# A change to a kernel

A Trainium2 kernel in raw Bass. Each change is traced through the code before it is run; then its result is given, and at the end why.

## The inputs

From the reference program:

~~~python
kernel_name = 'mk_seq_preln_d1_jaxref_r4_d73c2d'
_drawn_inputs = setup_inputs
def setup_inputs(seed: int=0):
    np.random.seed(seed)
    _w = jnp.asarray
    def _L0_attn_setup():
        import jax, jax.numpy as jnp
        import numpy as np
        D_MODEL = 256
        NUM_HEADS = 16
        B, S = (1, 1024)
        key = jax.random.key(seed)
        kx, kq, kk, kv, ko = jax.random.split(key, 5)
        std = (1.0 / D_MODEL) ** 0.5
        def trunc(k):
            return std * jax.random.truncated_normal(k, -3.0, 3.0, (D_MODEL, D_MODEL), dtype=jnp.float32)
        return {'x': jax.random.normal(kx, (B, S, D_MODEL), dtype=jnp.float32), 'W_Q': trunc(kq), 'W_K': trunc(kk), 'W_V': trunc(kv), 'W_O': trunc(ko)}
    _L0_attn_in = _L0_attn_setup()
    def _L0_ffn_setup():
        import jax, jax.numpy as jnp
        import numpy as np
        HIDDEN = 256
        MOE_FF = 128
        SHARED_FF = 704
        NUM_EXPERTS = 16
        TOP_K = 2
        NORM_TOPK = True
        key = jax.random.key(seed)
        ks = jax.random.split(key, 8)
        s = 0.02
        return {'layer_input': jax.random.normal(ks[0], (1, 512, HIDDEN), dtype=jnp.float32), 'gate_w': jax.random.normal(ks[1], (NUM_EXPERTS, HIDDEN), dtype=jnp.float32) * s, 'w_gate_up': jax.random.normal(ks[2], (NUM_EXPERTS, HIDDEN, 2 * MOE_FF), dtype=jnp.float32) * s, 'w_down': jax.random.normal(ks[3], (NUM_EXPERTS, MOE_FF, HIDDEN), dtype=jnp.float32) * s, 'shared_w_gate': jax.random.normal(ks[4], (SHARED_FF, HIDDEN), dtype=jnp.float32) * s, 'shared_w_up': jax.random.normal(ks[5], (SHARED_FF, HIDDEN), dtype=jnp.float32) * s, 'shared_w_down': jax.random.normal(ks[6], (HIDDEN, SHARED_FF), dtype=jnp.float32) * s, 'shared_gate_w': jax.random.normal(ks[7], (1, HIDDEN), dtype=jnp.float32) * s}
    _L0_ffn_in = _L0_ffn_setup()
    _d = {'L0_attn_x': _L0_attn_in['x'], 'L0_attn_W_Q': _L0_attn_in['W_Q'], 'L0_attn_W_K': _L0_attn_in['W_K'], 'L0_attn_W_V': _L0_attn_in['W_V'], 'L0_attn_W_O': _L0_attn_in['W_O'], 'L0_ffn_gate_w': _L0_ffn_in['gate_w'], 'L0_ffn_w_gate_up': _L0_ffn_in['w_gate_up'], 'L0_ffn_w_down': _L0_ffn_in['w_down'], 'L0_ffn_shared_w_gate': _L0_ffn_in['shared_w_gate'], 'L0_ffn_shared_w_up': _L0_ffn_in['shared_w_up'], 'L0_ffn_shared_w_down': _L0_ffn_in['shared_w_down'], 'L0_ffn_shared_gate_w': _L0_ffn_in['shared_gate_w']}
    _x0 = _d['L0_attn_x']
    _d['L0_attn_x'] = jax.random.normal(jax.random.fold_in(jax.random.key(seed), 1), (8, 512, 256), dtype=_x0.dtype)
    del _x0
    return _d
def setup_inputs(seed=0):
    import zlib
    import numpy as np
    out = dict(_drawn_inputs(seed))
    spreads = {}
    factors = {'L0_ffn_gate_w': 7.261,
     'L0_ffn_w_gate_up': 6.734,
     'L0_ffn_w_down': 6.73,
     'L0_ffn_shared_w_gate': 4.117,
     'L0_ffn_shared_w_up': 4.06,
     'L0_ffn_shared_w_down': 4.078,
     'L0_ffn_shared_gate_w': 8.0}
    for name, (base, spread) in spreads.items():
        noise = np.random.default_rng([zlib.crc32(name.encode()), seed]).standard_normal(out[name].shape)
        drawn = base * np.exp(spread * noise) if base else spread * noise
        out[name] = jnp.asarray(drawn.astype(out[name].dtype))
    for name, factor in factors.items():
        out[name] = (out[name] * factor).astype(out[name].dtype)
    return out
~~~

## The kernel

This version passes the check below. Parts that the changes do not touch are left out, as marked.

~~~python
import concourse.bass as bass
from concourse import mybir
from contextlib import ExitStack
P = 128
B, S, D = 8, 512, 256
H, DH = 16, 16
DK = D // P
TB = S // P
NT = B * TB
HU = 8
GH = 4
UNITS = H // HU
GROUPS = HU // GH
STRIP = P // GH
E = 16
# ... lines 16 to 51 left out
def steps_of(kind):
    before = kind in ("full", "eighth", "last")
    this = kind in ("first", "full", "eighth")
    after = kind in ("first", "full")
# ... lines 56 to 70 left out
    steps += only(before, ("x2T", 0), ("x2T", 1), ("L", 0), ("L", 1))
# ... lines 72 to 75 left out
class Work:
    def __init__(self, it, kind):
        self.steps, self.kind = steps_of(kind), kind
# ... lines 79 to 81 left out
    def amount(steps, what):
# ... lines 83 to 86 left out
        if what == "chain":
# ... lines 88 to 91 left out
    def base(self, what):
        if self.kind == "start":
            return 0
        base = self.amount(steps_of("start"), what)
        if self.kind == "first":
            return base
        full, eighth = (self.amount(steps_of(k), what) for k in ("full", "eighth"))
        base += self.amount(steps_of("first"), what)
        if self.kind == "last":
            return base + (B - 2) * full + eighth
        return (self.it - 1) * full + base
    def before(self, what, kind, which):
        return self.base(what) + self.amount(self.steps[:self.steps.index((kind, which))], what)
    def upto(self, what, kind, which):
        return self.base(what) + self.amount(self.steps[:self.steps.index((kind, which)) + 1], what)
# ... lines 107 to 111 left out
    def needed(self, kind, which):
# ... lines 113 to 115 left out
        return [] if self.kind == "start" else [(e, self.base(e)) for e in ("act", "dve")]
assert Work.amount(steps_of("full"), "ready") % WORK_BANKS == 0
def is_number(value, *which):
    return isinstance(value, int) and value in which
class Chain:
    def __init__(self, engine, sem, base=0):
        self.engine, self.sem, self.base, self.n = engine, sem, base, 0
    def step(self, instruction):
        instruction.then_inc(self.sem, 1)
        self.n += 1
    def wait(self):
        self.engine.wait_ge(self.sem, self.base + self.n)
class Ticks(Chain):
# ... lines 129 to 131 left out
    def start(self, base):
        self.base, self.n = base, 0
    def tick(self):
        self.wait()
        self.step(self.tiny())
def exact_product(pe, out, stationary, moving, start, stop):
    (s_hi, s_lo), (m_hi, m_lo) = stationary, moving
# ... lines 139 to 145 stand in the diff
        return ctx.enter_context(nc.sbuf_tensor(name, shape, dt))
    def ps(name, shape):
        return ctx.enter_context(nc.psum_tensor(name, shape, f32))
    def sem(name):
        return ctx.enter_context(nc.semaphore(name))
    wstage = sb("wstage", [P, 4, DK, D], f32)
# ... lines 152 to 158 stand in the diff
    zeros = sb("zeros", [P, 4, D], f32)
    xb = sb("xb", [P, TB, D], f32)
    xn = sb("xn", [P, TB, D], f32)
    xT_hi = sb("xT_hi", [P, DK, S], f32r)
    xT_lo = sb("xT_lo", [P, DK, S], f32r)
    qk_sb = sb("qk_sb", [P, 2, 2, S], f32r)
    q_st = [sb(f"q_st{u}", [P, HU, S], f32r) for u in range(UNITS)]
    k_st = [sb(f"k_st{u}", [P, HU, S], f32r) for u in range(UNITS)]
# ... lines 167 to 169 left out
    max_row = [sb(f"max_row{u}", [HU, S], f32r) for u in range(UNITS)]
    o_raw = sb("o_raw", [P, 2, S], f32)
    inverse = sb("inverse", [P, TB, GH], f32)
    o_tok = sb("o_tok", [P, TB, D], f32)
    oT_hi, oT_lo = sb("oT_hi", [P, DK, S], f32r), sb("oT_lo", [P, DK, S], f32r)
    xres = sb("xres", [P, TB, D], f32)
    x1 = sb("x1", [P, TB, D], f32)
    xn2 = sb("xn2", [P, TB, D], f32)
    x2T = sb("x2T", [P, DK, S], f32)
# ... lines 179 to 183 left out
    ps_o = ps("ps_o", [P, S])
    ps_w = ps("ps_w", [P, WORK_BANKS, BANK])
    weights_in, gates_in = sem("weights_in"), sem("gates_in")
    stack_made = [sem(f"stack_made{u}") for u in range(UNITS)]
    zeros_made, weights_split = sem("zeros_made"), sem("weights_split")
# ... lines 189 to 201 left out
    dve_chain, pool_chain, dve_ticks, pool_ticks = (sem(n) for n in ("dve_chain", "pool_chain", "dve_ticks", "pool_ticks"))
    x_v = x.rearrange("b (t p) d -> b p t d", p=P)
    x1_v = x1_dram.rearrange("(b t p) d -> b p t d", b=B, p=P)
    xn2_v = xn2_dram.rearrange("(b t p) d -> b p t d", b=B, p=P)
# ... lines 206 to 210 left out
    def iterations(engine, body):
        body(0, "first")
        with engine.Fori(1, B - 1) as it:
            body(it, "full")
        body(B - 1, "eighth")
        body(B, "last")
    def has(kind):
        return kind in ("full", "eighth", "last"), kind != "last", kind in ("first", "full")
# ... lines 219 to 221 left out
    block = ctx.enter_context(nc.Block())
    @block.sync
    def _(sp):
        sp.dma_start(xb[:, :, :], batch(x_v, 0)).then_inc(x_in, 16)
        for n, w in enumerate((wq, wk, wv, wo)):
            sp.dma_start(wstage[:, n], w).then_inc(weights_in, 16)
        sp.dma_start(gates_sb[:, :, :], gates).then_inc(gates_in, 16)
        def stack_out_of_sbuf(w, u):
            sp.wait_ge(freed["dve"], w.freed("K", u)[1])
            for op in range(2):
                sp.dma_start(qk_dram[u, op], qk_sb[:, op].bitcast(f32)).then_inc(stack_out, 16)
# ... lines 233 to 246 left out
        def body(it, kind):
            w = Work(it, kind)
            before, this, after = has(kind)
# ... lines 250 to 259 left out
            if kind == "first":
                sp.wait_ge(zeros_made, 1)
                for n in range(MOE_TILES // 4):
                    sp.dma_start(xg_dram[n * 4:(n + 1) * 4].rearrange("t p d -> p t d"), zeros[:, :, :]).then_inc(zero_rows_out, 16)
            if before:
# ... lines 265 to 267 left out
                sp.dma_start(batch(xn2_v, it - 1), xn2[:, :, :]).then_inc(xn2_out, 16)
# ... lines 269 to 277 left out
        sp.wait_ge(x1_out, 16 * (B + 1))
        sp.wait_ge(xn2_out, 16 * (B + 1))
        sp.wait_ge(zero_rows_out, 16 * (MOE_TILES // 4))
    @block.gpsimd
    def _(pool):
# ... lines 283 to 291 left out
        first.wait()
        for m in (ident, ident16):
            first.step(pool.affine_select(out=m[:, :], in_=m[:, :], compare_op=ALU.not_equal, fill=1.0, base=0,
                                          pattern=[[-1, P]], channel_multiplier=1))
        first.step(pool.affine_select(out=mask16[:, :], in_=mask16[:, :], compare_op=ALU.is_ge, fill=NEG, base=0,
                                      pattern=[[-1, P]], channel_multiplier=1))
# ... lines 298 to 302 left out
        def layer_norm(n, source, target, base):
            chain = Chain(pool, pool_chain, base)
            mv = mean_var[n]
            chain.step(pool.tensor_scalar(out=rstd[n][:, :], in0=mv[:, :, 1], scalar1=EPS, scalar2=None, op0=ALU.add))
            chain.wait()
            chain.step(pool.tensor_tensor(out=rstd[n][:, :], in0=rstd[n][:, :], in1=minus_half[:, :], op=ALU.pow))
            chain.wait()
# ... lines 310 to 314 left out
        def masks(q, g):
            for p in range(PAIRS):
# ... lines 317 to 319 left out
                for first_col, step, number in [[(0, BANK, 2)], [(0, BANK, 2), (3 * P, BANK, 2)], [(0, 2 * P, 4)]][(p >= 2) + (p >= 4)]:
                    diagonal = v.rearrange("p (k n) -> p k n", n=step)[:, :, first_col:first_col + P]
                    last = pool.affine_select(out=diagonal, in_=diagonal, compare_op=ALU.is_ge, fill=0.0, base=0,
                                              pattern=[[0, number], [1, P]], channel_multiplier=-1)
                last.then_inc(mask_done, 1)
        LN_STEPS = 2
# ... lines 326 to 333 left out
        def body(it, kind):
            w = Work(it, kind)
            base = tiny + LN_STEPS if kind == "first" else tiny + 2 * LN_STEPS + (it - 1) * 2 * LN_STEPS
# ... lines 337 to 339 left out
            if kind == "last":
                base = base - LN_STEPS
                ticks.base -= LN_TICKS
            before, this, after = has(kind)
            if before:
                for g in range(GROUPS):
                    masks(2 * it - 1, g)
            if after:
                pool.wait_ge(work_ready, w.base("ready"))
                norm_x(it + 1, base)
                base = base + LN_STEPS
            if this:
                masks(2 * it, 0)
            if before:
                pool.wait_ge(moments_done[1], it)
                pool.wait_ge(xn2_out, 16 * it)
                pool.wait_ge(work_ready, w.base("ready"))
                ticks.tick()
                _, last = layer_norm(1, x1, xn2, base)
# ... lines 359 to 363 left out
    def _(act):
        def step(w, it, kind, which):
            if kind in EMPTIED_BY and kind not in ("max", "oT", "O", "L"):
                act.wait_ge(work_ready, w.upto("ready", kind, which))
                bank = ps_w[:, w.bank(kind, which), :]
            if kind == "xT":
                act.activation(xT_hi[:, which, :], bank, ACT.Copy).then_inc(hi_done, 1)
            elif kind == "Q":
                q = (it + 1) * UNITS if which == 0 and w.kind != "start" else it * UNITS + which
                if not is_number(q, 0):
                    act.wait_ge(stack_out, 32 * q)
                act.activation(qk_sb[:, 0, 0, :], bank, ACT.Copy, scale=SCALE).then_inc(hi_done, 1)
            elif kind == "K":
                act.activation(qk_sb[:, 1, 0, :], bank, ACT.Copy).then_inc(hi_done, 1)
            elif kind == "oTT":
                act.activation(oT_hi[:, which, :], bank, ACT.Copy).then_inc(hi_done, 1)
            elif kind == "mT":
                if w.kind != "first":
                    act.wait_ge(max_row_in[which], 16 * it)
                act.activation(max_row[which][:, :], bank[0:HU, :], ACT.Copy).then_inc(freed["act"], 1)
            elif kind == "V":
                act.activation(v_aug[:, 2 * which:2 * which + 2, :, 0:DH], bank.rearrange("p (t h d) -> p t h d", t=2, h=H), ACT.Copy)\
                   .then_inc(freed["act"], 1)
            elif kind == "x2T":
                act.activation(x2T[:, which, :], bank, ACT.Copy).then_inc(freed["act"], 1)
            elif kind == "S":
                u, g, p = which
                G = GROUPS * (2 * it - u) + g
                if p == 0 and not is_number(G, 0, 1):
                    act.wait_ge(pv_done, G - 1)
                act.wait_ge(scores_ready, PAIRS * G + p + 1)
                act.activation(probs[:, g, p * PAIR:(p + 1) * PAIR], ps_s[:, (PAIRS * g + p) % 2, :], ACT.Exp).then_inc(exp_done, 1)
            elif kind == "PV":
                G = group_of(it, which)
                act.wait_ge(pv_done, G + 1)
                if w.kind != "first":
                    act.wait_ge(work_ready, w.base("ready") if which in (1, 2) else w.upto("ready", "oT", {3: 1, 0: 2}[which]))
                act.activation(o_raw[:, which % 2, :], ps_o[:, :], ACT.Copy).then_inc(o_copied, 1)
        def body(it, kind):
            w = Work(it, kind)
            for name, which in w.steps:
                step(w, it, name, which)
        body(0, "start")
# ... lines 407 to 419 stand in the diff
            for t in range(TB):
                chain.step(dve.bn_stats(out=stats[n][:, t, :], in_=source[:, t, :]))
            chain.wait()
# ... lines 423 to 426 left out
            return chain.n
        def lower(w, kind, which, hi_part, lo_part, scale=1.0):
            dve.wait_ge(hi_done, w.upto("hi", kind, which))
            dve.scalar_tensor_tensor(out=lo_part, in0=ps_w[:, w.bank(kind, which), :], scalar=scale,
                                     in1=hi_part.bitcast(f32), op0=ALU.mult, op1=ALU.subtract).then_inc(freed["dve"], 1)
        def step(w, it, kind, which):
# ... lines 433 to 447 left out
                dve.tensor_reduce(out=neg_max[u][:, qt, h:h + len(heads)],
                                  in_=bank[:, 0:len(heads) * width].rearrange("p (h n) -> p h n", h=len(heads)),
                                  axis=AX.X, op=ALU.max, negate=True).then_inc(freed["dve"], 1)
# ... lines 451 to 457 stand in the diff
                dve.tensor_tensor(out=o_tok[:, :, head * DH:(head + GH) * DH].rearrange("p t (h d) -> p t h d", h=GH), in0=v[:, :, :, 0:DH],
                                  in1=inverse[:, :, :].unsqueeze(3).to_broadcast([P, TB, GH, DH]), op=ALU.mult).then_inc(freed["dve"], 1)
            elif kind == "O":
                if which == 0:
                    dve.wait_ge(xres_in, 16 * it)
                    dve.wait_ge(x1_out, 16 * it)
                    dve.wait_ge(xn2_out, 16 * it)
                dve.tensor_tensor(out=x1[:, 2 * which:2 * which + 2, :], in0=bank.rearrange("p (t d) -> p t d", t=2),
# ... lines 466 to 472 stand in the diff
                else:
                    dve.wait_ge(x_in, 16 if w.kind == "start" else 16 * (it + 2))
                    moments(0, xb, base)
            elif kind == "L":
                dve.tensor_copy(logits_all[:, bass.ds((it - 1) * TB + 2 * which, 2), :],
                                bank[:, 0:2 * LOGITS].rearrange("p (t e) -> p t e", t=2)).then_inc(freed["dve"], 1)
        def body(it, kind):
            w = Work(it, kind)
            for name, which in w.steps:
# ... lines 482 to 487 stand in the diff
            step(start, 0, name, which)
        dve.memset(k_st[1][ROW_M:P].bitcast(f32), 1.0).then_inc(stack_made[1], 1)
        iterations(dve, body)
    @block.tensor
    def _(pe):
# ... lines 493 to 496 left out
        def transposed(w, kind, k, source):
            out = bank_for(w, kind, k)
            for t in range(TB):
                last = pe.transpose(out[:, t * P:(t + 1) * P], source[:, t, k * P:(k + 1) * P], ident[:, :])
            last.then_inc(work_ready, 1)
        def project_qk(w, kind, u):
            out, n, cols = bank_for(w, kind, u), ("Q", "K").index(kind), slice(u * P, (u + 1) * P)
            for k in range(DK):
                last = exact_product(pe, out, (w_hi[:, n, k, cols], w_lo[:, n, k, cols]), (xT_hi[:, k, :], xT_lo[:, k, :]),
                                     start=k == 0, stop=k == DK - 1)
            last.then_inc(work_ready, 1)
        def project_tokens(w, kind, which, parts, n):
            out = bank_for(w, kind, which)
            for t in (2 * which, 2 * which + 1):
                for k in range(DK):
                    last = exact_product(pe, out[:, (t % 2) * D:(t % 2 + 1) * D], tuple(v[:, k, t * P:(t + 1) * P] for v in parts),
                                         (w_hi[:, n, k, :], w_lo[:, n, k, :]), start=k == 0, stop=k == DK - 1)
# ... lines 514 to 527 left out
        def score_pair(it, q, u, g, p):
# ... lines 529 to 531 left out
            if not is_number(n, 0, 1):
                pe.wait_ge(exp_done, n - 1)
            for hh in range(GH):
                for kt in range(TB):
                    pair, col, width = block_of(hh, kt)
                    if pair == p:
                        h = g * GH + hh
                        last = pe.matmul(ps_s[:, (PAIRS * g + p) % 2, col:col + width], k_st[u][0:ROWS_ALL, h, kt * P:(kt + 1) * P],
                                         q_st[u][0:ROWS_ALL, h, kt * P:S], start=True, stop=True)
            last.then_inc(scores_ready, 1)
        def p_v(q, u, g):
            G = GROUPS * q + g
            pe.wait_ge(mask_done, PAIRS * (G + 1))
            if not is_number(G, 0):
                pe.wait_ge(o_copied, G)
            for kt in range(TB):
                for hh in range(GH):
                    pair, col, width = block_of(hh, kt)
                    last = pe.matmul(ps_o[hh * STRIP:(hh + 1) * STRIP, kt * P:S], v_aug[:, kt, u * HU + g * GH + hh, :],
                                     probs[:, g, pair * PAIR + col:pair * PAIR + col + width], start=kt == 0, stop=kt == TB - 1)
            last.then_inc(pv_done, 1)
        def max_rows(w, u):
            out = bank_for(w, "mT", u)
            pe.wait_ge(freed["dve"], w.freed("max", (u, GROUPS - 1, len(MAX_JOBS) - 1))[1])
            for t in range(TB):
                last = pe.transpose(out[0:HU, t * P:(t + 1) * P], neg_max[u][:, t, :], ident[:, :])
            last.then_inc(work_ready, 1)
        def step(w, it, kind, which):
            if kind == "xT":
                if which == 0:
                    pe.wait_ge(xn_done, 1 if w.kind == "start" else it + 2)
                transposed(w, kind, which, xn)
# ... lines 564 to 567 left out
            elif kind == "S":
# ... lines 569 to 581 left out
            elif kind == "oT":
# ... lines 583 to 585 left out
                for t in range(TB):
                    last = pe.transpose(out[:, t * P:(t + 1) * P], o_raw[:, which % 2, t * P:(t + 1) * P], ident[:, :])
# ... lines 588 to 609 left out
        def body(it, kind):
            w = Work(it, kind)
            for name, which in w.steps:
                step(w, it, name, which)
        pe.wait_ge(pool_chain, POOL_CONSTS)
        pe.wait_ge(weights_split, 1)
# ... lines 616 to 619 left out
FT = (FF + P - 1) // P
FF_LAST = FF - (FT - 1) * P
F = 128
EW = DK * 2 * F + D
MOE_TILES = (2 * B * S + E * (P - 1)) // P
MOE_TILES += -MOE_TILES % 4
TILE_PAIRS = MOE_TILES // 2
# ... lines 627 to 633 stand in the diff
        return ctx.enter_context(nc.sbuf_tensor(name, shape, dt))
    def sem(name):
        return ctx.enter_context(nc.semaphore(name))
    iota_e, iota_t = sb("iota_e", [P, E]), sb("iota_t", [P, MOE_TILES])
    before, ones = sb("before", [P, P], bf16), sb("ones", [P, P], bf16)
# ... lines 639 to 641 left out
    hot = sb("hot", [P, 2, NT, E])
    both = sb("both", [P, NT, E], bf16)
    counts, incl, excl = sb("counts", [P, E, NT]), sb("incl", [P, E, NT]), sb("excl", [P, E, NT])
    one_col = sb("one_col", [P, E * NT])
    total, tiles_i, tiles = sb("total", [P, E]), sb("tiles_i", [P, E], i32), sb("tiles", [P, E])
    tiles_to, tiles_before, base = sb("tiles_to", [P, E]), sb("tiles_before", [P, E]), sb("base", [P, E])
    slot_of, slot_f = sb("slot_of", [P, NT, E]), sb("slot_f", [P, 2, NT])
    passed, expert_f = sb("passed", [P, MOE_TILES, E]), sb("expert_f", [P, MOE_TILES])
    ps_rank = ctx.enter_context(nc.psum_tensor("ps_rank", [P, NT, E], f32))
    ps_count = ctx.enter_context(nc.psum_tensor("ps_count", [P, NT, E], f32))
# ... lines 652 to 658 stand in the diff
        width = FF if src is shared_up else EW
        for first in range(0, src.shape[1], width):
            cols = slice(first, first + width)
            chunks.append((src[:, cols], hi[:, cols], lo[:, cols]))
# ... lines 663 to 672 stand in the diff
        pool.iota(iota_t[:, :], pattern=[[1, MOE_TILES]], base=0, channel_multiplier=0, allow_small_or_imprecise_dtypes=True).then_inc(consts_done, 1)
        pool.memset(one_col[:, :], 1.0).then_inc(consts_done, 1)
        pool.memset(ones[:, :], 1.0).then_inc(consts_done, 1)
        pool.memset(before[:, :], 1.0).then_inc(consts_raw, 1)
        pool.wait_ge(consts_raw, 1)
        pool.affine_select(out=before[:, :], in_=before[:, :], compare_op=ALU.is_gt, fill=0.0, base=0,
                           pattern=[[1, P]], channel_multiplier=-1).then_inc(consts_done, 1)
        for n, (_, hi, lo) in enumerate(chunks):
            pool.wait_ge(hi_done, n + 1)
            pool.tensor_tensor(out=lo, in0=stage[:, n % 2, 0:hi.shape[1]], in1=hi.bitcast(f32), op=ALU.subtract).then_inc(lo_done, 1)
    @block.scalar
    def _(act):
        for n, (_, hi, _) in enumerate(chunks):
# ... lines 686 to 689 left out
            act.activation(hi, stage[:, n % 2, 0:hi.shape[1]], ACT.Copy).then_inc(hi_done, 1)
    @block.tensor
    def _(pe):
# ... lines 693 to 695 left out
        pe.matmul(ps_rank[:, :, :].rearrange("p t e -> p (t e)"), before[:, :], flat, start=True, stop=True)
        pe.matmul(ps_count[:, :, :].rearrange("p t e -> p (t e)"), ones[:, :], flat, start=True, stop=True).then_inc(counts_ready, 1)
    @block.vector
    def _(dve):
        chain = Chain(dve, dve_steps)
        def do(instruction):
            chain.step(instruction)
            chain.wait()
        for t in range(NT):
            chain.step(dve.max(out=top[:, t, :], in_=logits_all[:, t, 0:E]))
        chain.wait()
        dve.tensor_tensor(out=args[:, 0, :], in0=top[:, :, 1], in1=top[:, :, 0], op=ALU.subtract).then_inc(args_ready, 1)
        dve.tensor_scalar(out=args[:, 1, :], in0=logits_all[:, :, E], scalar1=-1.0, scalar2=None, op0=ALU.mult).then_inc(args_ready, 1)
        for t in range(NT):
            chain.step(dve.max_index(out=index[:, t, :], in_max=top[:, t, :], in_values=logits_all[:, t, 0:E]))
        chain.wait()
        do(dve.tensor_copy(index_f[:, :, :], index[:, :, 0:2]))
        dve.wait_ge(consts_done, 5)
        for c in range(2):
            chain.step(dve.tensor_tensor(out=hot[:, c], in0=iota_e[:, :].unsqueeze(1).to_broadcast([P, NT, E]),
                                         in1=index_f[:, :, c].unsqueeze(2).to_broadcast([P, NT, E]), op=ALU.is_equal))
        chain.wait()
# ... lines 718 to 721 left out
        dve.tensor_copy(weight[:, 0, :], args[:, 0, :])
        dve.tensor_tensor(out=weight[:, 1, :], in0=exps[:, 0, :], in1=args[:, 0, :], op=ALU.mult)
        dve.tensor_copy(gate[:, :], args[:, 1, :])
# ... lines 725 to 728 left out
        do(dve.tensor_tensor(out=excl[:, :, :], in0=incl[:, :, :], in1=counts[:, :, :], op=ALU.subtract))
# ... lines 730 to 733 left out
        do(dve.tensor_tensor_scan(tiles_to[:, :], one_col[:, 0:E], tiles[:, :], 0.0, ALU.mult, ALU.add))
        do(dve.tensor_tensor(out=tiles_before[:, :], in0=tiles_to[:, :], in1=tiles[:, :], op=ALU.subtract))
        do(dve.scalar_tensor_tensor(out=base[:, :], in0=tiles_before[:, :], scalar=float(P), in1=excl[:, :, 0], op0=ALU.mult, op1=ALU.subtract))
        do(dve.tensor_tensor(out=excl[:, :, :], in0=excl[:, :, :], in1=base[:, :].unsqueeze(2).to_broadcast([P, E, NT]), op=ALU.add))
# ... lines 738 to 741 left out
        dve.tensor_copy(slots[:, :, :], slot_f[:, :, :])
        do(dve.tensor_tensor(out=passed[:, :, :], in0=iota_t[:, :].unsqueeze(2).to_broadcast([P, MOE_TILES, E]),
                             in1=tiles_to[:, :].unsqueeze(1).to_broadcast([P, MOE_TILES, E]), op=ALU.is_ge))
# ... lines 745 to 751 stand in the diff
        return ctx.enter_context(nc.sbuf_tensor(name, shape, dt))
    def sem(name):
# ... lines 754 to 761 stand in the diff
    h_hi, h_lo = sb("h_hi", [P, FT, S], f32r), sb("h_lo", [P, FT, S], f32r)
    xg, y_e = (v.rearrange("p (two t) d -> p two t d", two=2) for v in (xn[:, :, :], x1[:, :, :]))
    xgT_hi, xgT_lo = xT_hi, xT_lo
    hT_hi, hT_lo = (v[:, 0:2, 0:2 * P] for v in (h_hi, h_lo))
    silu_e, h_e = (v[:, :, 0:2 * F].rearrange("p two (t f) -> p two t f", t=2) for v in (silu, h))
    srow = sb("srow", [P, 2, TB, D])
# ... lines 768 to 774 stand in the diff
    up_ready, silu_done, h_done, h_hi_done, h_split = (sem(n) for n in ("up_ready", "silu_done", "h_done", "h_hi_done", "h_split"))
    down_ready, y_done = sem("down_ready"), sem("y_done")
    rows_in, scattered = [sem("rows_in0"), sem("rows_in1")], [sem("scattered0"), sem("scattered1")]
    moe_in, moe_out = [sem("moe_in0"), sem("moe_in1")], [sem("moe_out0"), sem("moe_out1")]
    m_xT, m_xT_hi, m_xT_split = sem("m_xT"), sem("m_xT_hi"), sem("m_xT_split")
    m_up, m_silu, m_h = sem("m_up"), sem("m_silu"), sem("m_h")
    m_hT, m_hT_hi, m_hT_split = sem("m_hT"), sem("m_hT_hi"), sem("m_hT_split")
# ... lines 782 to 785 left out
    x1_v, xn2_v, y1_v = rows(x1_dram), rows(xn2_dram), rows(y1_dram)
    out_v = out.rearrange("b (t p) d -> b p t d", p=P)
    xg_pairs, yg_pairs = (v.rearrange("(q t) p d -> q p t d", t=2) for v in (xg_dram, yg_dram))
    SCATTERS = 2 * TB * 16
    def item(view, n):
        return view[n] if isinstance(n, int) else view[bass.ds(n, 1)].squeeze(0)
    PER = E // HALF
# ... lines 793 to 811 left out
    block = ctx.enter_context(nc.Block())
    @block.sync
    def _(sp):
        def load_xn(b):
            sp.dma_start(xn[:, :, :], item(xn2_v, b)).then_inc(xn_in, 16)
        def load_x1(b):
            sp.wait_ge(x1_left, 16 * b)
            sp.dma_start(x1[:, :, :], item(x1_v, b)).then_inc(x1_in, 16)
        def load_next_xn(b, more):
            if more:
                sp.wait_ge(xT_ready, DK * (b + 1))
                load_xn(b + 1)
# ... lines 824 to 832 stand in the diff
                    sp.wait_ge(w_split, e - 1)
                sp.dma_start(stage[:, i % 2, :], item(experts, e)).then_inc(stage_in[i % 2], 16)
            sp.wait_ge(y_done, TB * (b + 1))
            sp.dma_start(item(y1_v, b), x1[:, :, :]).then_inc(x1_left, 16)
        def load_pair(q, par):
            if not is_number(q, 0, 1):
                sp.wait_ge(m_xT, q - 1)
            sp.dma_start(xg[:, par], item(xg_pairs, q)).then_inc(moe_in[par], 16)
        def two_pairs(q, more):
            if more:
                load_pair(q + 2, 0)
                load_pair(q + 3, 1)
        def tiles():
            for par in range(2):
                sp.wait_ge(scattered[par], SCATTERS * HALF)
# ... lines 848 to 850 left out
            load_xn(HALF)
# ... lines 852 to 854 left out
        def load_y1(b):
            sp.dma_start(y1[:, :, :], item(y1_v, b)).then_inc(y1_in, 16)
        def second_half(b, more):
            load_x1(b)
            load_next_xn(b, more)
            sp.wait_ge(both_added, 2 * TB * (b - HALF) + TB)
            sp.dma_start(item(out_v, b - HALF), y1[:, :, :]).then_inc(result_out, 16)
            if more:
                sp.wait_ge(result_out, 16 * (b - HALF + 1))
# ... lines 864 to 884 stand in the diff
        for par in range(2):
            pool.wait_ge(scattered[par], SCATTERS * HALF)
            pool.wait_ge(moe_out[par], 8 * TILE_PAIRS)
        for m in range(NT):
# ... lines 889 to 892 left out
            for c in range(2):
                pool.indirect_dma_start(out=back[:, m % TB, c, :], out_offset=None, in_=yg_rows,
                                        in_offset=bass.IndirectOffsetOnAxis(ap=slots[:, c, n:n + 1], axis=0)).then_inc(gathered[m % TB], 16)
    @block.scalar
    def _(act):
# ... lines 898 to 901 left out
        def shared(b, more, beside=None):
# ... lines 903 to 915 left out
            if more:
                split_xT(b + 1)
        def first_half(b, more):
            def split_expert(i):
                e = b * PER + i
                act.wait_ge(stage_in[i % 2], 8 * (e - i % 2) + 16)
                act.activation(expert(e, 0, 0, EW), stage[:, i % 2, :], ACT.Copy).then_inc(w_hi_done, 1)
            shared(b, more, split_expert)
# ... lines 924 to 926 left out
        def two_pairs(q, more):
            for par in range(2):
                act.wait_ge(m_up, q + par + 1)
                if not is_number(q, 0):
                    act.wait_ge(m_h, q + par - 1)
                act.activation(silu_e[:, par], ps[:, UP_BANK + par, :].rearrange("p (t f) -> p t f", t=2)[:, :, 0:F], ACT.Silu)\
                   .then_inc(m_silu, 1)
            for par in range(2):
                if more:
# ... lines 936 to 938 left out
            for par in range(2):
                act.wait_ge(m_down, q + par + 1)
                if not is_number(q, 0):
# ... lines 942 to 944 left out
                act.dma_start(item(yg_pairs, q + par), y_e[:, par]).then_inc(moe_out[par], 16)
# ... lines 946 to 952 left out
    def _(dve):
        def split_xT(b):
            for k in range(DK):
                dve.wait_ge(xT_hi_done, b * DK + (k + 1))
                dve.tensor_tensor(out=xT_lo[:, k, :], in0=ps[:, k, :], in1=xT_hi[:, k, :].bitcast(f32), op=ALU.subtract).then_inc(xT_split, 1)
        def shared(b, more, beside):
            for j in range(FT + 1):
# ... lines 960 to 966 left out
                if j > 0:
                    dve.wait_ge(h_hi_done, n)
                    dve.tensor_tensor(out=h_lo[0:width(j - 1), j - 1, :], in0=h[0:width(j - 1), (j - 1) % 2, :],
                                      in1=h_hi[0:width(j - 1), j - 1, :].bitcast(f32), op=ALU.subtract).then_inc(h_split, 1)
                if 1 <= j <= PER:
                    beside(j - 1)
            if more:
                split_xT(b + 1)
            dve.wait_ge(x1_in, 16 * (b + 1))
            for t in range(TB):
                dve.wait_ge(down_ready, b * 2 + (t // 2 + 1))
                dve.scalar_tensor_tensor(out=x1[:, t, :], in0=ps[:, 6 + t // 2, (t % 2) * D:(t % 2 + 1) * D],
                                         scalar=gate[:, bass.ds(b * TB + t, 1)], in1=x1[:, t, :], op0=ALU.mult, op1=ALU.add).then_inc(y_done, 1)
        def add_rows(c, t, n, buffer, done):
            dve.scalar_tensor_tensor(out=buffer[:, t, :], in0=back[:, t, c, :], scalar=weight[:, c, bass.ds(n, 1)],
# ... lines 982 to 988 left out
        def first_half(b, more):
            def split_expert(i):
                e = b * PER + i
                dve.wait_ge(w_hi_done, e + 1)
                dve.tensor_tensor(out=expert(e, 1, 0, EW), in0=stage[:, i % 2, :], in1=expert(e, 0, 0, EW).bitcast(f32),
                                  op=ALU.subtract).then_inc(w_split, 1)
            shared(b, more, split_expert)
        def split_x(q, par):
            dve.wait_ge(m_xT_hi, q + 1)
            dve.tensor_tensor(out=xgT_lo[:, par, :], in0=ps[:, X_BANK + par, :], in1=xgT_hi[:, par, :].bitcast(f32), op=ALU.subtract)\
               .then_inc(m_xT_split, 1)
        def two_pairs(q, more):
            for par in range(2):
                dve.wait_ge(m_silu, q + par + 1)
                if not is_number(q, 0):
                    dve.wait_ge(m_hT, q + par - 1)
                dve.tensor_tensor(out=h_e[:, par], in0=ps[:, UP_BANK + par, :].rearrange("p (t f) -> p t f", t=2)[:, :, F:2 * F],
                                  in1=silu_e[:, par], op=ALU.mult).then_inc(m_h, 1)
            for par in range(2):
                if more:
                    split_x(q + 2 + par, par)
                dve.wait_ge(m_hT_hi, q + par + 1)
                dve.tensor_tensor(out=hT_lo[:, par, :], in0=ps[:, H_BANK + par, 0:2 * P], in1=hT_hi[:, par, :].bitcast(f32),
                                  op=ALU.subtract).then_inc(m_hT_split, 1)
# ... lines 1013 to 1016 left out
        def second_half(b, more):
# ... lines 1018 to 1023 left out
            shared(b, more, add_old)
# ... lines 1025 to 1028 left out
            for t in range(TB):
                add_second(m + t, t, b * TB + t, x1)
        two_halves(dve, split_xT, first_half, tiles, second_half)
# ... lines 1032 to 1038 stand in the diff
                    last = pe.transpose(ps[:, k, t * P:(t + 1) * P], xn[:, t, k * P:(k + 1) * P], ident[:, :])
                last.then_inc(xT_ready, 1)
        def shared(b, more):
# ... lines 1042 to 1051 left out
            if more:
                transpose_xn(b + 1)
            pe.wait_ge(y_done, b * TB)
            for j in range(FT):
                pe.wait_ge(h_split, b * FT + j + 1)
                for t in range(TB):
                    last = exact_product(pe, ps[:, 6 + t // 2, (t % 2) * D:(t % 2 + 1) * D],
                                         tuple(v[0:width(j), j, t * P:(t + 1) * P] for v in (h_hi, h_lo)),
                                         tuple(v[0:width(j), j * D:(j + 1) * D] for v in (down_hi, down_lo)),
                                         start=j == 0 and t % 2 == 0, stop=j == FT - 1 and t % 2 == 1)
                    if j == FT - 1 and t % 2:
                        last.then_inc(down_ready, 1)
        def experts_of(q):
            return [pe.value_load(tile_expert[0:1, bass.ds(q * 2 + t, 1)], min_val=0, max_val=E - 1) for t in range(2)]
        def transpose_x(q, par):
            pe.wait_ge(moe_in[par], 8 * (q - par) + 16)
            if not is_number(q, 0, 1):
                pe.wait_ge(m_xT_split, q - 1)
            for n in range(2 * DK):
                t, k = divmod(n, DK)
                last = pe.transpose(ps[:, X_BANK + par, n * P:(n + 1) * P], xg[:, par, t, k * P:(k + 1) * P], ident[:, :])
# ... lines 1073 to 1080 stand in the diff
                                     tuple(v[:, par, n * P:(n + 1) * P] for v in (xgT_hi, xgT_lo)),
                                     tuple(expert(chosen[t], part, k * 2 * F, (k + 1) * 2 * F) for part in range(2)),
                                     start=k == 0, stop=k == DK - 1)
# ... lines 1084 to 1091 stand in the diff
        def project_down(q, par, chosen):
            pe.wait_ge(m_hT_split, q + 1)
            if not is_number(q, 0, 1):
                pe.wait_ge(m_y, q - 1)
            for t in range(2):
                last = exact_product(pe, ps[:, Y_BANK + par, t * D:(t + 1) * D], tuple(v[:, par, t * P:(t + 1) * P] for v in (hT_hi, hT_lo)),
# ... lines 1098 to 1126 stand in the diff
    dram = lambda name, shape: nc.dram_tensor(name, shape, f32).ap()
    x1_dram, xn2_dram, y1_dram = (dram(n, [B * S, D]) for n in ("x1_dram", "xn2_dram", "y1_dram"))
    qk_dram = dram("qk_dram", [UNITS, 2, P, 2, S])
    xg_dram, yg_dram = (dram(n, [MOE_TILES, P, D]) for n in ("xg_dram", "yg_dram"))
    with ExitStack() as whole:
        sb = lambda name, shape, dt: whole.enter_context(nc.sbuf_tensor(name, shape, dt))
# ... lines 1133 to 1148 stand in the diff
    import concourse.bacc as bacc
    from concourse.bass_utils import run_bass_kernel_spmd
    def by_input(w):
        w = np.asarray(w)
        return np.ascontiguousarray(w.T.reshape(-1, P, w.shape[0]).transpose(1, 0, 2))
    gates = by_input(np.concatenate([np.asarray(L0_ffn_gate_w), np.asarray(L0_ffn_shared_gate_w)]))
# ... lines 1155 to 1157 left out
    shared_up = by_input(np.concatenate(tiles)).reshape(P, -1)
    down = np.zeros((FT * P, D), np.float32)
    down[:FF] = np.asarray(L0_ffn_shared_w_down).T
    shared_down = np.ascontiguousarray(down.reshape(FT, P, D).transpose(1, 0, 2)).reshape(P, -1)
    gate_up = np.asarray(L0_ffn_w_gate_up).reshape(E, DK, P, 2 * F).transpose(0, 2, 1, 3).reshape(E, P, -1)
    experts = np.ascontiguousarray(np.concatenate([gate_up, np.asarray(L0_ffn_w_down)], axis=2))
    arrays = {"x": np.asarray(L0_attn_x), "wq": by_input(L0_attn_W_Q), "wk": by_input(L0_attn_W_K), "wv": by_input(L0_attn_W_V),
              "wo": by_input(L0_attn_W_O), "gates": gates, "shared_up": shared_up, "shared_down": shared_down, "experts": experts}
    nc = bacc.Bacc("TRN2", target_bir_lowering=False, num_devices=1)
    args = [nc.dram_tensor(n, a.shape, mybir.dt.from_np(a.dtype), kind="ExternalInput").ap() for n, a in arrays.items()]
    out = nc.dram_tensor("out", (B, S, D), mybir.dt.float32, kind="ExternalOutput").ap()
# ... lines 1169 to 1171 left out
~~~

## The check

Each version is built for the chip and then run in the instruction-level simulator with its race detector on. The run must end, and the outputs must be finite and agree with the reference within bounds. A version can fail by a data race, a semaphore race, a deadlock, NaN or inf, wrong values, a read of memory that it has not written, or a refusal by the build. The simulator fills memory that was never written with NaN and refuses most reads of bytes that still belong to an earlier tile. The race detector takes semaphore waits and drains, with what follows from them, as order. Queue order serves between TensorE's matmuls and transposes, except in the row-tile case below; on another engine it does not order a compute instruction's write after an earlier compute instruction's read, whatever the distance. It also counts as data races, when nothing orders them, two engines on one PSUM bank and 32-partition quadrant, reads included; two matmuls from different row tiles of one tiling mode into one bank and quadrant; and two Pool instructions in which different Q7 cores both read or both write the same 16 partitions, the cores being counted from each operand's start partition. A wait on an engine's compute instruction covers its earlier compute instructions. Most reads of SBUF or PSUM bytes last written under another tensor's name are refused, padding included.

## Change 1, to the kernel above

~~~diff
--- before.py
+++ after.py
@@ -139,7 +139,7 @@
     pe.matmul(out, s_hi, m_hi, start=start, stop=False)
     pe.matmul(out, s_hi, m_lo, start=False, stop=False)
     return pe.matmul(out, s_lo, m_hi, start=False, stop=stop)
-def build_attention(nc, ctx, x, wq, wk, wv, wo, gates, logits_all, qk_dram, x1_dram, xn2_dram, xg_dram):
+def build_attention(nc, ctx, ident, x, wq, wk, wv, wo, gates, logits_all, qk_dram, x1_dram, xn2_dram, xg_dram):
     f32, f32r, bf16 = mybir.dt.float32, mybir.dt.float32r, mybir.dt.bfloat16
     ALU, ACT, AX = mybir.AluOpType, mybir.ActivationFunctionType, mybir.AxisListType
     def sb(name, shape, dt):
@@ -152,7 +152,6 @@
     w_hi = sb("w_hi", [P, 4, DK, D], f32r)
     w_lo = sb("w_lo", [P, 4, DK, D], f32r)
     gates_sb = sb("gates_sb", [P, DK, LOGITS], f32)
-    ident = sb("ident", [P, P], f32)
     ident16 = sb("ident16", [P, P], bf16)
     mask16 = sb("mask16", [P, P], bf16)
     minus_half = sb("minus_half", [P, TB], f32)
@@ -407,13 +406,7 @@
         iterations(act, body)
     @block.vector
     def _(dve):
-        at_start = Chain(dve, dve_chain)
-        dve.wait_ge(weights_in, 64)
-        at_start.step(dve.tensor_copy(w_hi[:, :, :, :], wstage[:, :, :, :]))
-        at_start.wait()
-        dve.tensor_tensor(out=w_lo[:, :, :, :], in0=wstage[:, :, :, :], in1=w_hi[:, :, :, :].bitcast(f32), op=ALU.subtract)\
-           .then_inc(weights_split, 1)
-        at_start = at_start.n
+        PARTS_STEPS = 1
         ticks = Ticks(dve, dve_ticks, lambda: dve.memset(dve_scratch[:, :], 0.0))
         def moments(n, source, base):
             chain = Chain(dve, dve_chain, base)
@@ -451,7 +444,7 @@
             elif kind == "oT":
                 dve.wait_ge(freed["dve"], w.before("dve", kind, which))
                 v = bank.rearrange("p (t h c) -> p t h c", t=TB, h=GH)
-                chain = Chain(dve, dve_chain, w.before("chain", kind, which) + at_start)
+                chain = Chain(dve, dve_chain, w.before("chain", kind, which) + PARTS_STEPS)
                 chain.step(dve.reciprocal(inverse[:, :, :], v[:, :, :, DH]))
                 chain.wait()
                 head = {0: 0, 1: GH, 2: HU, 3: HU + GH}[which]
@@ -466,7 +459,7 @@
                                   in1=xres[:, 2 * which:2 * which + 2, :], op=ALU.add).then_inc(freed["dve"], 1)
             elif kind in ("moments_x", "moments_x1"):
                 ticks.start(w.before("ticks", kind, which))
-                base = w.before("chain", kind, which) + at_start
+                base = w.before("chain", kind, which) + (0 if w.kind == "start" else PARTS_STEPS)
                 if kind == "moments_x1":
                     dve.wait_ge(freed["dve"], w.freed("O", 1)[1])
                     moments(1, x1, base)
@@ -482,6 +475,12 @@
                 step(w, it, name, which)
         start = Work(0, "start")
         step(start, 0, "moments_x", 0)
+        dve.wait_ge(weights_in, 64)
+        parts = Chain(dve, dve_chain, TB)
+        parts.step(dve.tensor_copy(w_hi[:, :, :, :], wstage[:, :, :, :]))
+        parts.wait()
+        dve.tensor_tensor(out=w_lo[:, :, :, :], in0=wstage[:, :, :, :], in1=w_hi[:, :, :, :].bitcast(f32), op=ALU.subtract)\
+           .then_inc(weights_split, 1)
         dve.memset(k_st[0][0:ROW_M].bitcast(f32), 0.0).then_inc(stack_made[0], 1)
         dve.memset(k_st[0][ROW_M:P].bitcast(f32), 1.0).then_inc(stack_made[0], 1)
         for name, which in start.steps[1:]:
@@ -627,7 +626,7 @@
 X_BANK, UP_BANK, H_BANK, Y_BANK = 0, 2, 4, 6
 SLOTS = MOE_TILES * P
 HALF = B // 2
-def build_routing(nc, ctx, logits_all, slots, tile_expert, weight, gate, shared_up, shared_down, stage, up_parts, down_parts):
+def build_routing(nc, ctx, logits_all, slots, tile_expert, weight, gate, xn2_dram, xn, shared_up, shared_down, stage, up_parts, down_parts):
     f32, bf16, i32, u32 = mybir.dt.float32, mybir.dt.bfloat16, mybir.dt.int32, mybir.dt.uint32
     ALU, ACT, AX = mybir.AluOpType, mybir.ActivationFunctionType, mybir.AxisListType
     def sb(name, shape, dt=f32):
@@ -652,7 +651,7 @@
     consts_done, consts_raw = sem("consts_done"), sem("consts_raw")
     args_ready, exps_ready = sem("args_ready"), sem("exps_ready")
     choices_ready, counts_ready = sem("choices_ready"), sem("counts_ready")
-    dve_steps = sem("dve_steps")
+    dve_steps, first_in = sem("dve_steps"), sem("first_in")
     stage_in, hi_done, lo_done = [sem("w_stage_in0"), sem("w_stage_in1")], sem("w_hi_made"), sem("w_lo_made")
     chunks = []
     for src, (hi, lo) in ((shared_up, up_parts), (shared_down, down_parts)):
@@ -663,10 +662,12 @@
     block = ctx.enter_context(nc.Block())
     @block.sync
     def _(sp):
+        sp.dma_start(xn[:, :, :], xn2_dram[0:S].rearrange("(t p) d -> p t d", p=P)).then_inc(first_in, 16)
         for n, (src, _, _) in enumerate(chunks):
             if n >= 2:
                 sp.wait_ge(lo_done, n - 1)
             sp.dma_start(stage[:, n % 2, 0:src.shape[1]], src).then_inc(stage_in[n % 2], 16)
+        sp.wait_ge(first_in, 16)
     @block.gpsimd
     def _(pool):
         pool.iota(iota_e[:, :], pattern=[[1, E]], base=0, channel_multiplier=0, allow_small_or_imprecise_dtypes=True).then_inc(consts_done, 1)
@@ -745,7 +746,7 @@
         do(dve.tensor_reduce(out=expert_f[:, :], in_=passed[:, :, :], axis=AX.X, op=ALU.add))
         dve.tensor_scalar(out=tile_expert[:, :], in0=expert_f[:, :], scalar1=float(E - 1), scalar2=None, op0=ALU.min)
 def build_ffn(nc, ctx, slots, tile_expert, weight, gate, x1_dram, xn2_dram, xg_dram, yg_dram, y1_dram,
-              stage, up_parts, down_parts, experts, out):
+              ident, xn, stage, up_parts, down_parts, experts, out):
     f32, f32r = mybir.dt.float32, mybir.dt.float32r
     ALU, ACT = mybir.AluOpType, mybir.ActivationFunctionType
     def sb(name, shape, dt=f32):
@@ -754,8 +755,6 @@
         return ctx.enter_context(nc.semaphore(name))
     (up_hi, up_lo), (down_hi, down_lo) = up_parts, down_parts
     ex = sb("ex", [P, E, 2, EW], f32r)
-    ident = sb("ident_f", [P, P])
-    xn = sb("xn_f", [P, TB, D])
     x1 = sb("x1_f", [P, TB, D])
     xT_hi, xT_lo = sb("xT_hi_f", [P, DK, S], f32r), sb("xT_lo_f", [P, DK, S], f32r)
     silu, h = sb("silu", [P, 2, S]), sb("h", [P, 2, S])
@@ -768,7 +767,6 @@
     back = srow[:, :, :, :].rearrange("p a (t c) d -> p (a t) c d", c=2)
     y1 = sb("y1", [P, TB, D])
     ps = ctx.enter_context(nc.psum_tensor("ps_f", [P, 8, BANK], f32))
-    ident_made = sem("ident_made")
     stage_in, w_hi_done, w_split = [sem("stage_in0"), sem("stage_in1")], sem("w_hi_done"), sem("w_split")
     xn_in, x1_in, x1_left = sem("xn_in"), sem("x1_in_f"), sem("x1_left")
     xT_ready, xT_hi_done, xT_split = sem("xT_ready"), sem("xT_hi_done"), sem("xT_split")
@@ -824,9 +822,6 @@
         def first_half(b, more):
             load_x1(b)
             load_next_xn(b, more)
-            for par in range(2):
-                sp.wait_ge(scattered[par], SCATTERS * b)
-                sp.dma_start(srow[:, par], item(xn2_v, b * 2 + par)).then_inc(rows_in[par], 16)
             for i in range(PER):
                 e = b * PER + i
                 if not is_number(e, 0, 1):
@@ -864,21 +859,21 @@
                 load_y1(b - HALF + 1)
             sp.wait_ge(both_added, 2 * TB * (b - HALF + 1))
             sp.dma_start(item(out_v, b), x1[:, :, :]).then_inc(x1_left, 16)
-        load_xn(0)
         two_halves(sp, lambda b: None, first_half, tiles, second_half)
         sp.wait_ge(result_out, 16 * HALF)
         sp.wait_ge(x1_left, 16 * B)
     @block.gpsimd
     def _(pool):
-        pool.memset(ident[:, :], 0.0).then_inc(ident_made, 1)
-        pool.wait_ge(ident_made, 1)
-        pool.affine_select(out=ident[:, :], in_=ident[:, :], compare_op=ALU.not_equal, fill=1.0, base=0,
-                           pattern=[[-1, P]], channel_multiplier=1).then_inc(ident_made, 1)
         xg_rows, yg_rows = (v.rearrange("n p d -> (n p) d") for v in (xg_dram, yg_dram))
+        for b in range(2):
+            pool.dma_start(srow[:, b], xn2_v[b]).then_inc(rows_in[b], 16)
         for n in range(NT):
             b, t = divmod(n, TB)
             if t == 0:
                 pool.wait_ge(rows_in[b % 2], 16 * (b // 2 + 1))
+            if t == 2 and 1 <= b < B - 1:
+                pool.wait_ge(scattered[(b - 1) % 2], SCATTERS * ((b - 1) // 2 + 1))
+                pool.dma_start(srow[:, (b - 1) % 2], xn2_v[b + 1]).then_inc(rows_in[(b - 1) % 2], 16)
             for c in range(2):
                 pool.indirect_dma_start(out=xg_rows, out_offset=bass.IndirectOffsetOnAxis(ap=slots[:, c, n:n + 1], axis=0),
                                         in_=srow[:, b % 2, t, :], in_offset=None).then_inc(scattered[b % 2], 16)
@@ -1032,7 +1027,8 @@
     @block.tensor
     def _(pe):
         def transpose_xn(b):
-            pe.wait_ge(xn_in, 16 * (b + 1))
+            if not is_number(b, 0):
+                pe.wait_ge(xn_in, 16 * b)
             pe.wait_ge(xT_split, b * DK)
             for k in range(DK):
                 for t in range(TB):
@@ -1073,8 +1069,6 @@
             last.then_inc(m_xT, 1)
         def gate_and_up(q, par, chosen):
             pe.wait_ge(m_xT_split, q + 1)
-            if not is_number(q, 0, 1):
-                pe.wait_ge(m_h, q - 1)
             for n in range(2 * DK):
                 t, k = divmod(n, DK)
                 last = exact_product(pe, ps[:, UP_BANK + par, t * 2 * F:(t + 1) * 2 * F],
@@ -1084,8 +1078,6 @@
             last.then_inc(m_up, 1)
         def transpose_h(q, par):
             pe.wait_ge(m_h, q + 1)
-            if not is_number(q, 0, 1):
-                pe.wait_ge(m_hT_split, q - 1)
             for t in range(2):
                 last = pe.transpose(ps[:, H_BANK + par, t * P:(t + 1) * P], h_e[:, par, t, :], ident[:, :])
             last.then_inc(m_hT, 1)
@@ -1098,29 +1090,30 @@
                                      tuple(expert(chosen[t], part, DK * 2 * F, EW) for part in range(2)), start=True, stop=True)
             last.then_inc(m_down, 1)
         def two_pairs(q, more):
+            if more:
+                transpose_x(q + 2, 0)
             chosen = []
             for par in range(2):
                 chosen.append(experts_of(q + par))
                 gate_and_up(q + par, par, chosen[par])
-            for par in range(2):
-                if more:
-                    transpose_x(q + 2 + par, par)
-                transpose_h(q + par, par)
+            transpose_h(q, 0)
+            if more:
+                transpose_x(q + 3, 1)
+            transpose_h(q + 1, 1)
             for par in range(2):
                 project_down(q + par, par, chosen[par])
         def tiles():
-            pe.wait_ge(w_split, E)
             pe.wait_ge(xT_split, HALF * DK)
+            for par in range(2):
+                transpose_x(par, par)
             pe.wait_ge(h_done, HALF * FT)
             pe.wait_ge(y_done, HALF * TB)
-            for par in range(2):
-                transpose_x(par, par)
+            pe.wait_ge(w_split, E)
             pairs_loop(pe, two_pairs)
             pe.wait_ge(m_xT_split, TILE_PAIRS)
             pe.wait_ge(m_h, TILE_PAIRS)
             pe.wait_ge(m_hT_split, TILE_PAIRS)
             pe.wait_ge(m_y, TILE_PAIRS)
-        pe.wait_ge(ident_made, 2)
         two_halves(pe, transpose_xn, shared, tiles, shared)
 def block_program(nc, x, wq, wk, wv, wo, gates, shared_up, shared_down, experts, out):
     f32, i32 = mybir.dt.float32, mybir.dt.int32
@@ -1133,16 +1126,18 @@
         logits_all = sb("logits_all", [P, NT, LOGITS], f32)
         slots, tile_expert = sb("slots", [P, 2, NT], i32), sb("tile_expert", [P, MOE_TILES], i32)
         weight, gate = sb("weight", [P, 2, NT], f32), sb("gate", [P, NT], f32)
+        ident = sb("ident", [P, P], f32)
         with ExitStack() as ctx:
-            build_attention(nc, ctx, x, wq, wk, wv, wo, gates, logits_all, qk_dram, x1_dram, xn2_dram, xg_dram)
+            build_attention(nc, ctx, ident, x, wq, wk, wv, wo, gates, logits_all, qk_dram, x1_dram, xn2_dram, xg_dram)
+        xn = sb("xn_f", [P, TB, D], f32)
         stage = sb("stage", [P, 2, EW], f32)
         up_parts, down_parts = ([sb(f"{n}_{part}", [P, width], mybir.dt.float32r) for part in ("hi", "lo")]
                                 for n, width in (("up", DK * 2 * FF), ("down", FT * D)))
         with ExitStack() as ctx:
-            build_routing(nc, ctx, logits_all, slots, tile_expert, weight, gate, shared_up, shared_down, stage, up_parts, down_parts)
+            build_routing(nc, ctx, logits_all, slots, tile_expert, weight, gate, xn2_dram, xn, shared_up, shared_down, stage, up_parts, down_parts)
         with ExitStack() as ctx:
             build_ffn(nc, ctx, slots, tile_expert, weight, gate, x1_dram, xn2_dram, xg_dram, yg_dram, y1_dram,
-                      stage, up_parts, down_parts, experts, out)
+                      ident, xn, stage, up_parts, down_parts, experts, out)
 def kernel(L0_attn_x, L0_attn_W_Q, L0_attn_W_K, L0_attn_W_V, L0_attn_W_O, L0_ffn_gate_w, L0_ffn_w_gate_up, L0_ffn_w_down,
            L0_ffn_shared_w_gate, L0_ffn_shared_w_up, L0_ffn_shared_w_down, L0_ffn_shared_gate_w):
     import numpy as np
~~~

### Trace

1. The diff in order.
 - `ident` leaves attention's allocations and arrives as an argument.
 - The w_hi/w_lo split on the DVE moves after `step(start, 0, "moments_x", 0)`. Its chain base is TB, and `PARTS_STEPS = 1` replaces `at_start`.
 - Routing gains a DMA of xn2 batch 0 into `xn`, semaphore `first_in`, and an end wait.
 - The FFN loses its own `ident_f`, `xn_f`, `ident_made` and `load_xn(0)`.
 - The srow loads move from SP to Pool (`rows_in`, `scattered`).
 - `transpose_xn` waits `xn_in` at 16*b instead of 16*(b+1).
 - `gate_and_up` loses its `m_h` wait, and `transpose_h` loses its `m_hT_split` wait.
 - PE's `two_pairs` and `tiles` are reordered.
 - `ident` and `xn_f` are allocated in the `whole` stack.

2. dve_chain values. The start `moments` has base 0, and its TB=4 bn_stats steps bring the semaphore to 4, with `chain.wait()` at 4. Then `Chain(dve, dve_chain, TB)` steps to 5 and waits 5, so w_lo reads a finished w_hi. In the first "first"-kind moments, `w.before("chain")` holds start's 4, plus 1 = 5, and the wait is at 9. Could the omitted lines 423-426 add a chain step? They are not printed. The old code added one constant to the same per-step count, and that shows nothing either way. The printed steps give 4.
 Could start hold a second moments_x, which would take offset 0 after the split? `x_in, 16 if w.kind == "start"` and PE's `xn_done, 1 if w.kind == "start"` describe one batch in start, and `start.steps[1:]` follows the explicit first step. The base fits that.

3. Does moving the split block anything? Moments need only `x_in` >= 16, and xb is SP's first DMA. PE waits `weights_split` 1, which the DVE reaches after `weights_in` 64 from four unconditional DMAs. There is no cycle. w_lo's increment covers the w_hi copy through the chain wait.

4. `ident`: Pool writes it in attention under the name "ident", and PE there waits `POOL_CONSTS`. The FFN reads the same tensor two blocks later, and nothing writes it in between. It stays allocated in `whole`, so no later tensor can overlay it. The removed `ident_made` waits guarded only the removed Pool writes.

5. `xn_f`: 4*256*4 = 4096 bytes, allocated after attention's stack closes. Routing grows by this and 512 bytes of ident. Routing's big items are stage 6144, up 2*11264, down 2*6144, hot 4096 and passed 5120, about 50 KB, far below 208 KiB. The FFN and attention totals do not grow. The new DMA reads xn2_dram after SP's `wait_ge(xn2_out, 16 * (B + 1))`, and writes bytes freed at a block end, as `stage` beside it does. Completion is held by `sp.wait_ge(first_in, 16)` before routing's block ends, so the unguarded PE read of batch 0 in the FFN is after it. `tile_expert` crosses the same block end with no semaphore.

6. `xn_in`: SP loads 1, 2, 3, then `load_xn(HALF)`, then 5, 6, 7. Load b makes the total 16*b. Batch 1 waits 16, batch 4 waits 64 (four loads), batch 7 waits 112. The loads are spaced by `xT_ready, DK * (b + 1)`, so two are not in flight together within a half. The integer 0 call skips the wait; `transpose_xn(b + 1)` with a register b keeps it.

7. Pool's srow loop, SCATTERS = 2*4*16 = 128. The prologue loads batches 0 and 1, giving rows_in 16 each. At b=1, t=2 it waits scattered[0] >= 128, which is exactly batch 0's eight scatters, then loads batch 2 into slot 0, rows_in[0] = 32. b=2, t=0 waits 16*2 = 32. b=2, t=2 waits scattered[1] >= 128 and loads 3. b=6, t=2 waits scattered[1] >= 128*(5//2+1) = 384, from batches 1, 3 and 5, and loads 7 into slot 1. b=7 waits rows_in[1] >= 64: four loads. Each wait equals everything issued so far on that semaphore, so an early partial count cannot satisfy it. The Trainium skill on DMA engines asks for the full completion count, not queue order, before a dependent DMA; these are full counts. b=7 loads nothing, because `b < B - 1`. Totals reach 512 = SCATTERS*HALF: SP awaits `scattered[par]`'s before its xg load of `par`, and Pool awaits both before `back` reuses srow. Plain and indirect DMAs are both legal from Pool.

8. The removed `m_h` wait before `gate_and_up(q)` protected UP_BANK+par from DVE's and ACT's reads of pair q-2. In the previous trip PE ran `transpose_h(q-2)` with `pe.wait_ge(m_h, q-1)`, the same value. DVE waits m_silu first, so ACT's read is included. Pairs 0 and 1 never had the wait; `h_done, HALF * FT` still precedes the loop.

9. The removed `m_hT_split` wait protected H_BANK from the reads of pair q-2. `project_down(q-2)` in the previous trip waits m_hT_split >= q-1 on PE, and DVE's split waits m_hT_hi. The order follows.

10. Does the early `transpose_x(q + 2, 0)` let someone overwrite xgT_hi[:, 0] before `gate_and_up(q, 0)` reads it? m_xT >= q+3 no longer implies that gate_and_up ran. But ACT's split sits in its second loop, after the first loop waited m_up at q+1 and q+2. DVE's xgT_lo write waits `m_xT_hi` q+3, which ACT raises after that. The m_up waits close both. For pair q+3, transpose_x comes after both gates.

11. X banks: transpose_x(q+2, 0) waits m_xT_split >= q+1, so bank 0 has been read by both engines. For pairs 0 and 1 the guard is `xT_split, HALF * DK` = 8, still ahead. They now run before h_done and y_done, but touch only banks 0 and 1, while shared's down output is in 6 and 7. ACT then overwrites xT_hi, read by shared(3)'s matmuls; these were issued before the transposes, and the Trainium skill on TensorE states that matmuls complete in program order, so m_xT covers them. `w_split` E still precedes the first expert read, and y_done the first Y_BANK write.

12. Deadlock in `tiles`: transposes 0 and 1 need moe_in from SP, which first passes `y_done` for batch 3. PE issued those down matmuls already, and DVE adds them without needing tiles. Lines 848-850 are not printed. In the loop, trip q=0: transpose_x(2,0) needs moe_in[0] >= 32; SP's load needs m_xT >= 1, already there, and m_xT_split >= 1 from the prologue. Middle trip q=20: m_xT_split >= 21 came from DVE's previous second loop, whose predecessor needs (m_hT_hi for earlier pairs) PE had already served. Transpose_x(23,1) follows transpose_h(20,0), matching ACT/DVE order split, hT, split, hT. In the last trip `more` is false, leaving both `gate_and_up` calls, both h transposes and both downs. m_xT is incremented in pair order 2, 3, so its counts keep their meaning.

13. Weighing: no fault was found. The riskiest new access is the early X transpose ahead of the gate matmuls, closed by ACT's `act.wait_ge(m_up, q + par + 1)` before its split. What remains is the unseen chain count in lines 423-426. The forecast is a pass.

Verdict before the run: it passes the check (chance of passing: 88 in 100).

### Result

The version passed the check.

## Why change 1 passed

A near version failed with a data race:

~~~text
PsumBankConflict: PSUM bank conflict (core 0): PE WRITE(ps_f) and the earlier Activation READ(ps_f) both use PSUM bank 0, partitions 0-31, and nothing orders them: the earlier instruction is Activation instruction #384 and engine PE is only synchronized with Activation instructions through #383.
Prior Instruction I-4529 : ACT Activation wait:S[m_xT]>=1 out=[dt.float32r@xT_hi_f_set:[[1024, 128], [1, 512]]] in=[dt.float32@ps_f_set:[[4096, 128], [1, 512]], 0, 1, 0] func=ActivationFunctionType.Copy  update:S[m_xT_hi]++1
[cut]
~~~

From that version to this one:

~~~diff
--- before.py
+++ after.py
@@ -1062,4 +1062,6 @@
         def transpose_x(q, par):
             pe.wait_ge(moe_in[par], 8 * (q - par) + 16)
+            if not is_number(q, 0, 1):
+                pe.wait_ge(m_xT_split, q - 1)
             for n in range(2 * DK):
                 t, k = divmod(n, DK)
~~~

The riskiest move is that `two_pairs` now starts with `transpose_x(q + 2, 0)`, ahead of `gate_and_up`. In the first trip, pair 2 is transposed into PSUM bank 0 while ACT may still be reading pair 0 there.

Inside `transpose_x`, `pe.wait_ge(m_xT_split, q - 1)` keeps it right: 1 for pair 2. DVE increments `m_xT_split` after its own read of the bank, and `split_x` first waits `m_xT_hi`, so ACT's read is covered too.

The near version lacked exactly these two lines. Its message names a PE write of bank 0 against an ACT copy that waits `m_xT` >= 1 and increments `m_xT_hi`: the pair 0 read. `moe_in` says that input rows landed in SBUF, not that ACT had read pair 0 from the bank, and nothing else ordered the write.

In the kernel before the change, `transpose_x` stood after both `gate_and_up` calls, whose `pe.wait_ge(m_xT_split, q + 1)` also ordered it.

The deciding rule, two engines on one bank and quadrant need an order, comes from the message and the Trainium skill's PSUM page, which reports the collision as a hardware error on trn2. The near version on a chip: not run.

The trace in hindsight. The forecast was right. Step 11 decided it: it names the `m_xT_split` >= q+1 wait before bank 0 is rewritten. Step 10 closes the separate SBUF risk to `xgT_hi` and `xgT_lo` through the `m_up` waits. Step 13 ranks that SBUF risk first, while the near run shows the bank wait to be equally needed. Recounted: 128, 384 and 512 for `scattered`, 64 for `rows_in[1]`, and 32 for `moe_in[0]` all hold. Step 2 rests on left-out lines for the chain count, and step 12 partly for SP's, ACT's and DVE's prologue. The pass settles the doubts over the chain count and a deadlock in the simulator.

To carry over. When a PE write into a reused PSUM bank is moved ahead of the matmuls whose waits used to cover it, check that a wait still ahead of it on PE covers the last reader on every engine; here the DMA arrival wait, `moe_in`, does not free the bank.
